# A change to a kernel

A Trainium2 kernel in raw Bass. Each change is traced through the code before it is run; then its result is given, and at the end why.

## The inputs

The reference program's inputs, by name, type and shape:

~~~text
L0_attn_x: float32 [2, 1024, 128]
L0_attn_Wq: float32 [128, 128]
L0_attn_bq: float32 [128]
L0_attn_Wk: float32 [128, 128]
L0_attn_bk: float32 [128]
L0_attn_Wv: float32 [128, 128]
L0_attn_bv: float32 [128]
L0_attn_Wo: float32 [128, 128]
L0_attn_bo: float32 [128]
L0_ffn_w_gate: float32 [352, 128]
L0_ffn_w_up: float32 [352, 128]
L0_ffn_w_down: float32 [128, 352]
~~~

## The kernel

This version passes the check below.

~~~python
from contextlib import ExitStack
import concourse.bass as bass
from concourse import mybir
ALU = mybir.AluOpType
ACT = mybir.ActivationFunctionType
AX = mybir.AxisListType
F32 = mybir.dt.float32
F32R = mybir.dt.float32r
BF16 = mybir.dt.bfloat16
I32 = mybir.dt.int32
P = 128
BLOCK = 16
PER_CHUNK = 4
CHUNK = PER_CHUNK * P
LN_EPS = 1e-5
SCALE_FLOOR = 1e-12
TIE = 1.0 + 2.0 ** -21
SHIFT = 2.0 ** 22
LEAST = 1.5 * 2.0 ** 22
NEG_HIGH, NEG_LOW = -9984.0, -16.0
RSQRT_MAGIC = 1597463007.0
def layer_kernel(nc, x, wq, bq, wk, bk, wv, bv, wo, bo, w_gate, w_up, w_down, out):
    batches, seq, d = x.shape
    inner = w_gate.shape[0]
    tiles = batches * seq // P
    per_batch = seq // P
    chunks = tiles // PER_CHUNK
    k_parts = -(-inner // P)
    padded = k_parts * P
    last_part = inner - (k_parts - 1) * P
    blocks_h = inner // BLOCK
    blocks_x = CHUNK // BLOCK
    e_scale = float(d) ** -0.5
    assert d == P and seq % CHUNK == 0
    x_rows = x.rearrange("b s d -> (b s) d").rearrange("(t p) d -> p t d", p=P)
    out_rows = out.rearrange("b s d -> (b s) d").rearrange("(t p) d -> p t d", p=P)
    order = [0, 1, 2, 3, 4, 7, 6, 8, 5, 9, 15, 10, 14, 11, 13, 12]
    steps = tiles + 3
    qkv_of_step = {0: [("xnT", 1), ("qT", 1)], 1: [("kT", 1), ("vT", 1)], 2: [("v", 1)],
                   3: [("xnT", 2), ("qT", 2)], 4: [("kT", 2), ("vT", 2)], 5: [("v", 2), ("xnT", 3)],
                   6: [("qT", 3), ("kT", 3)], 7: [("vT", 3)], 8: [("v", 3)]}
    low_of_step = {1: ("q", 1), 2: ("k", 1), 4: ("q", 2), 5: ("k", 2), 7: ("q", 3), 8: ("k", 3)}
    layer_norm_of_step = {1: 2, 4: 3}
    quantised_from_step = {1: 0, 2: 3, 3: 7}
    assert tiles == 16 and per_batch == 8 and sorted(order) == list(range(tiles))
    def keys_of(p):
        return order[p] % per_batch + 1
    def halves(p):
        return -(-keys_of(p) // 4)
    def quantised_chunk(i, part):
        return next((c for c, first in quantised_from_step.items() if first + part == i), None)
    fills = [(k, 0) for k in ("xnT", "qT", "kT", "vT", "v", "wgT", "wuT", "xqT")]
    for i in range(steps):
        if 1 <= i <= tiles:
            fills += [(f"pT{h}", i - 1) for h in range(halves(i - 1))]
        if 3 <= i <= tiles + 2:
            fills.append(("down", i - 3))
        if 2 <= i <= tiles + 1:
            fills.append(("hT", i - 2))
        if 1 <= i <= tiles:
            fills.append(("yT", i - 1))
        if i == 1:
            fills.append(("wdT", 0))
        fills += qkv_of_step.get(i, [])
        if quantised_chunk(i, 3) is not None:
            fills.append(("xqT", quantised_chunk(i, 3)))
    place = {key: n for n, key in enumerate(fills)}
    outs_of_step = [[t for t in range(tiles) if min(max(order.index(t) + 2, t + 4), steps - 1) == i] for i in range(steps)]
    out_order = [t for ts in outs_of_step for t in ts]
    with ExitStack() as ctx:
        def sb(name, shape, dt=F32):
            return ctx.enter_context(nc.sbuf_tensor(name, shape, dt))
        def sem(name):
            return ctx.enter_context(nc.semaphore(name))
        x_sb = sb("x_sb", [P, tiles, d])
        wq_sb, wk_sb, wv_sb, wo_sb = (sb(n, [P, d]) for n in ("wq_sb", "wk_sb", "wv_sb", "wo_sb"))
        bq_col, bk_col, bv_col, bq_scaled = (sb(n, [P, 1]) for n in ("bq_col", "bk_col", "bv_col", "bq_scaled"))
        bo_all = sb("bo_all", [P, d])
        w_raw = sb("w_raw", [P, 3, padded])
        w_norm = sb("w_norm", [P, 3, padded])
        w_magic = sb("w_magic", [P, 3, padded], BF16)
        w_q = sb("w_q", [P, 3, padded])
        w_T = sb("w_T", [P, 3, padded])
        w_high, w_low = sb("w_high", [P, 2, padded], F32R), sb("w_low", [P, 2, padded], F32R)
        xq_high, xq_low = sb("xq_high", [P, tiles * P], F32R), sb("xq_low", [P, tiles * P], F32R)
        q_high, q_low = sb("q_high", [P, tiles * P], F32R), sb("q_low", [P, tiles * P], F32R)
        k_high, k_low = sb("k_high", [P, tiles * P], F32R), sb("k_low", [P, tiles * P], F32R)
        w_stat = sb("w_stat", [P, 3, 4, padded // BLOCK])
        ident = sb("ident", [P, P])
        ident_bf = sb("ident_bf", [P, P], BF16)
        mask = sb("mask", [P, 2, P], BF16)
        stats = sb("stats", [P, tiles, 6])
        mean_var = sb("mean_var", [P, tiles, 2])
        neg_mean = sb("neg_mean", [P, tiles])
        var_eps = sb("var_eps", [P, tiles])
        rstd = sb("rstd", [P, 2, tiles])
        newton = sb("newton", [P, 2, tiles])
        xn = sb("xn", [P, tiles * d])
        xn_T = sb("xn_T", [P, 2, CHUNK])
        x_norm = sb("x_norm", [P, tiles * d])
        x_magic = sb("x_magic", [P, tiles * d], BF16)
        xq_T = sb("xq_T", [P, 2, CHUNK])
        x_stat = sb("x_stat", [P, chunks, 4, blocks_x])
        q_T = sb("q_T", [P, tiles * P])
        k_T = sb("k_T", [P, tiles * P])
        v_T = sb("v_T", [P, CHUNK])
        v_sb = sb("v_sb", [P, tiles * d])
        neg_max = sb("neg_max", [P, tiles])
        row_sum = sb("row_sum", [P, tiles])
        row_inv = sb("row_inv", [P, tiles])
        p_sb = sb("p_sb", [P, 2, seq])
        p_T = sb("p_T", [P, 2, seq])
        y_T = sb("y_T", [P, 2, P])
        z_sb = sb("z_sb", [P, tiles, d])
        ffn_sb = sb("ffn_sb", [P, 2, d])
        x_ffn = sb("x_ffn", [P, tiles, d])
        tanh_g = sb("tanh_g", [P, 2, inner])
        gated = sb("gated", [P, 2, inner])
        h_sb = sb("h_sb", [P, 2, inner])
        h_norm = sb("h_norm", [P, 2, inner])
        h_magic = sb("h_magic", [P, 2, inner], BF16)
        h_round = sb("h_round", [P, 2, inner])
        h_q = sb("h_q", [P, 2, padded])
        h_T = sb("h_T", [P, 2, padded])
        h_stat = sb("h_stat", [P, 2, 4, blocks_h])
        scores = ctx.enter_context(nc.psum_tensor("scores", [P, seq], F32))
        gate = ctx.enter_context(nc.psum_tensor("gate", [P, 512], F32))
        up = ctx.enter_context(nc.psum_tensor("up", [P, 512], F32))
        z_ps = ctx.enter_context(nc.psum_tensor("z_ps", [P, 512], F32))
        shared = [ctx.enter_context(nc.psum_tensor(f"shared{n}", [P, 512], F32)) for n in range(3)]
        w_low_done = sem("w_low_done")
        xq_low_done = sem("xq_low_done")
        qk_low_done = sem("qk_low_done")
        x_loaded = [sem(f"x_loaded{c}") for c in range(chunks)]
        ffn_weights_loaded = [sem(f"ffn_weights_loaded{n}") for n in range(3)]
        attn_weights_loaded = sem("attn_weights_loaded")
        bo_loaded = sem("bo_loaded")
        wo_loaded = sem("wo_loaded")
        cleared = sem("cleared")
        rows_cleared = sem("rows_cleared")
        constants_ready = sem("constants_ready")
        bank_filled = sem("bank_filled")
        bank_copied = sem("bank_copied")
        bias_scaled = sem("bias_scaled")
        stats_done = sem("stats_done")
        rstd_steps = sem("rstd_steps")
        xn_done = sem("xn_done")
        rstd_done = sem("rstd_done")
        scores_done = sem("scores_done")
        max_done = sem("max_done")
        exp_done = sem("exp_done")
        sum_inverted = sem("sum_inverted")
        z_done = sem("z_done")
        z_scaled = sem("z_scaled")
        gate_up_done = sem("gate_up_done")
        tanh_done = sem("tanh_done")
        gated_done = sem("gated_done")
        h_done = sem("h_done")
        xffn_done = sem("xffn_done")
        out_done = sem("out_done")
        stored = sem("stored")
        class Quant:
            def __init__(self, kind, src, norm, magic, rounded, q, stat, factor):
                self.src, self.norm, self.magic, self.rounded, self.q, self.stat = src, norm, magic, rounded, q, stat
                self.factor = factor
                self.amax_done = sem(f"{kind}_amax_done")
                self.scales_done = sem(f"{kind}_scales_done")
                self.inverse_done = sem(f"{kind}_inverse_done")
                self.normed_done = sem(f"{kind}_normed_done")
                self.magic_done = sem(f"{kind}_magic_done")
                self.sum_done = sem(f"{kind}_sum_done")
                self.rounded_done = sem(f"{kind}_rounded_done")
                self.quantised_done = sem(f"{kind}_quantised_done")
        def by_block(ap):
            return ap.rearrange("p (b j) -> p b j", j=BLOCK)
        def spread(ap, n):
            return ap.rearrange("p (b o) -> p b o", o=1).to_broadcast([P, n, BLOCK])
        wide = [padded, padded, inner]
        w_quant = Quant("w", [w_raw[:, n, :wide[n]] for n in range(3)], [w_norm[:, n, :wide[n]] for n in range(3)],
                        [w_magic[:, n, :wide[n]] for n in range(3)], [w_norm[:, n, :wide[n]] for n in range(3)],
                        [w_q[:, n, :wide[n]] for n in range(3)],
                        [[w_stat[:, n, k, :wide[n] // BLOCK] for k in range(4)] for n in range(3)], 1.0)
        def of_chunk(t):
            return [t[:, c * CHUNK:(c + 1) * CHUNK] for c in range(chunks)]
        x_quant = Quant("x", of_chunk(xn), of_chunk(x_norm), of_chunk(x_magic), of_chunk(x_norm), of_chunk(x_norm),
                        [[x_stat[:, c, k, :] for k in range(4)] for c in range(chunks)], 1.0)
        h_quant = Quant("h", [h_sb[:, i % 2, :] for i in range(tiles)], [h_norm[:, i % 2, :] for i in range(tiles)],
                        [h_magic[:, i % 2, :] for i in range(tiles)], [h_round[:, i % 2, :] for i in range(tiles)],
                        [h_q[:, i % 2, :inner] for i in range(tiles)],
                        [[h_stat[:, i % 2, k, :] for k in range(4)] for i in range(tiles)], 2.0)
        def tile_cols(t, i):
            return t[:, i * P:(i + 1) * P]
        block = ctx.enter_context(nc.Block())
        @block.sync
        def _(sp):
            for c in range(chunks):
                sp.dma_start(x_sb[:, c * PER_CHUNK:(c + 1) * PER_CHUNK, :],
                             x_rows[:, c * PER_CHUNK:(c + 1) * PER_CHUNK, :]).then_inc(x_loaded[c], 16)
                if c == 0:
                    for t, w in ((wq_sb, wq), (wk_sb, wk), (wv_sb, wv)):
                        sp.dma_start(t[:, :], w).then_inc(attn_weights_loaded, 16)
                    for t, b in ((bq_col, bq), (bk_col, bk), (bv_col, bv)):
                        sp.dma_start(t[:, :], b.rearrange("(p o) -> p o", o=1)).then_inc(attn_weights_loaded, 16)
                    sp.dma_start(wo_sb[:, :], wo).then_inc(wo_loaded, 16)
            sp.dma_start(bo_all[:, :], bo.rearrange("(o n) -> o n", o=1).to_broadcast([P, d])).then_inc(bo_loaded, 16)
            for n, t in enumerate(out_order):
                sp.wait_ge(out_done, n + 1)
                sp.dma_start(out_rows[:, t, :], x_ffn[:, t, :]).then_inc(stored, 16)
            sp.wait_ge(stored, 16 * tiles)
        @block.gpsimd
        def _(pool):
            pool.memset(w_q[:, 2, inner:padded], 0.0).then_inc(cleared, 1)
            pool.memset(h_q[:, :, inner:padded], 0.0).then_inc(cleared, 1)
            pool.memset(ident[:, :], 0.0).then_inc(cleared, 1)
            pool.memset(ident_bf[:, :], 0.0).then_inc(cleared, 1)
            pool.memset(mask[:, :, :], 0.0).then_inc(cleared, 1)
            pool.wait_ge(cleared, 5)
            for t in (ident, ident_bf):
                pool.affine_select(out=t[:, :], in_=t[:, :], compare_op=ALU.not_equal, fill=1.0, base=0,
                                   pattern=[[-1, P]], channel_multiplier=1).then_inc(constants_ready, 1)
            for n, value in enumerate((NEG_HIGH, NEG_LOW)):
                pool.affine_select(out=mask[:, n, :], in_=mask[:, n, :], compare_op=ALU.is_ge, fill=value, base=0,
                                   pattern=[[-1, P]], channel_multiplier=1).then_inc(constants_ready, 1)
            def normalise(q, j):
                pool.wait_ge(q.inverse_done, j + 1)
                if q is h_quant and j >= 2:
                    pool.wait_ge(q.rounded_done, j - 1)
                n = q.stat[j][2].shape[1]
                pool.tensor_tensor(by_block(q.norm[j]), by_block(q.src[j]), spread(q.stat[j][2], n),
                                   ALU.mult).then_inc(q.normed_done, 1)
            def dequantise(q, j):
                pool.wait_ge(q.rounded_done, j + 1)
                if q is h_quant and j >= 2:
                    pool.wait_ge(bank_filled, place[("hT", j - 2)] + 1)
                n = q.stat[j][3].shape[1]
                pool.tensor_tensor(by_block(q.q[j]), by_block(q.rounded[j]), spread(q.stat[j][3], n),
                                   ALU.mult).then_inc(q.quantised_done, 1)
            def add_ffn(i):
                pool.wait_ge(bank_copied, place[("down", i)] + 1)
                pool.tensor_tensor(x_ffn[:, i, :], ffn_sb[:, i % 2, :], x_sb[:, i, :],
                                   ALU.add).then_inc(xffn_done, 1)
            def layer_norm(c):
                pool.wait_ge(rstd_done, 1)
                for t in range(c * PER_CHUNK, (c + 1) * PER_CHUNK):
                    pool.tensor_scalar(tile_cols(xn, t), x_sb[:, t, :], neg_mean[:, t:t + 1], rstd[:, 1, t:t + 1],
                                       ALU.add, ALU.mult).then_inc(xn_done, 1)
            def low_part(low, full, high, key, done):
                pool.wait_ge(bank_copied, place[key] + 1)
                pool.tensor_tensor(low, full, high.bitcast(F32), ALU.subtract).then_inc(done, 1)
            def low_weights(n, key):
                low_part(w_low[:, n, :], w_T[:, n, :], w_high[:, n, :], (key, 0), w_low_done)
            def low_xq(c):
                cols = slice(c * CHUNK, (c + 1) * CHUNK)
                low_part(xq_low[:, cols], xq_T[:, c % 2, :], xq_high[:, cols], ("xqT", c), xq_low_done)
            def low_qk(which, c):
                cols = slice(c * CHUNK, (c + 1) * CHUNK)
                if which == "q":
                    low_part(q_low[:, cols], q_T[:, cols], q_high[:, cols], ("qT", c), qk_low_done)
                else:
                    low_part(k_low[:, cols], k_T[:, cols], k_high[:, cols], ("kT", c), qk_low_done)
            normalise(w_quant, 0)
            normalise(w_quant, 1)
            normalise(x_quant, 0)
            dequantise(w_quant, 0)
            dequantise(w_quant, 1)
            dequantise(x_quant, 0)
            low_qk("q", 0)
            low_qk("k", 0)
            low_weights(0, "wgT")
            low_weights(1, "wuT")
            layer_norm(1)
            low_xq(0)
            normalise(w_quant, 2)
            for i in range(steps):
                if 1 <= i <= tiles:
                    dequantise(h_quant, i - 1)
                if i >= 3:
                    add_ffn(i - 3)
                if i < tiles:
                    normalise(h_quant, i)
                if quantised_chunk(i, 0) is not None:
                    normalise(x_quant, quantised_chunk(i, 0))
                if quantised_chunk(i, 2) is not None:
                    dequantise(x_quant, quantised_chunk(i, 2))
                if i == 0:
                    dequantise(w_quant, 2)
                if quantised_chunk(i, 3) is not None:
                    low_xq(quantised_chunk(i, 3))
                if i in layer_norm_of_step:
                    layer_norm(layer_norm_of_step[i])
                if i in low_of_step:
                    low_qk(*low_of_step[i])
        @block.scalar
        def _(act):
            for n, w in enumerate((w_gate, w_up)):
                whole = (k_parts - 1) * P
                act.dma_start(w_raw[:, n, 0:whole].rearrange("p (t k) -> p t k", k=d),
                              w[0:whole, :].rearrange("(t p) k -> p t k", p=P)).then_inc(ffn_weights_loaded[n], 16)
                act.dma_start(w_raw[0:last_part, n, whole:padded], w[whole:inner, :]).then_inc(ffn_weights_loaded[n], 16)
            act.dma_start(w_raw[:, 2, 0:inner], w_down).then_inc(ffn_weights_loaded[2], 16)
            def empty(key, dst, src=slice(0, CHUNK), func=ACT.Copy, high=None, **kw):
                n = place[key]
                act.wait_ge(bank_filled, n + 1)
                if high is not None:
                    act.activation(high, shared[n % 3][:, src], func, **kw)
                act.activation(dst, shared[n % 3][:, src], func, **kw).then_inc(bank_copied, 1)
            def magic(q, j):
                act.wait_ge(q.normed_done, j + 1)
                if q is h_quant and j >= 2:
                    act.wait_ge(q.rounded_done, j - 1)
                act.activation(q.magic[j], q.norm[j], ACT.Abs, scale=SHIFT).then_inc(q.magic_done, 1)
            def empty_qkv(kind, c):
                cols = slice(c * CHUNK, (c + 1) * CHUNK)
                if kind == "xnT":
                    empty(("xnT", c), xn_T[:, c % 2, :])
                if kind == "qT":
                    empty(("qT", c), q_T[:, cols], func=ACT.Relu, high=q_high[:, cols], bias=bq_scaled[:, :],
                          scale=e_scale)
                if kind == "kT":
                    empty(("kT", c), k_T[:, cols], func=ACT.Relu, high=k_high[:, cols], bias=bk_col[:, :])
                if kind == "vT":
                    empty(("vT", c), v_T[:, :], func=ACT.Relu, bias=bv_col[:, :])
                if kind == "v":
                    empty(("v", c), v_sb[:, cols])
            act.wait_ge(attn_weights_loaded, 16 * 6)
            act.activation(bq_scaled[:, :], bq_col[:, :], ACT.Copy, scale=e_scale).then_inc(bias_scaled, 1)
            act.wait_ge(bias_scaled, 1)
            empty_qkv("xnT", 0)
            magic(w_quant, 0)
            magic(w_quant, 1)
            empty_qkv("qT", 0)
            magic(x_quant, 0)
            empty_qkv("kT", 0)
            empty_qkv("vT", 0)
            empty_qkv("v", 0)
            empty(("wgT", 0), w_T[:, 0, :], slice(0, padded), high=w_high[:, 0, :])
            empty(("wuT", 0), w_T[:, 1, :], slice(0, padded), high=w_high[:, 1, :])
            empty(("xqT", 0), xq_T[:, 0, :], high=xq_high[:, 0:CHUNK])
            for i in range(steps):
                if 1 <= i <= tiles:
                    p = i - 1
                    if p >= 2:
                        act.wait_ge(bank_filled, place[("yT", p - 2)] + 1)
                    for h in range(halves(p)):
                        width = min(keys_of(p) * P - h * 512, 512)
                        empty((f"pT{h}", p), p_T[:, p % 2, h * 512:h * 512 + width], slice(0, width))
                if 3 <= i <= tiles + 2:
                    j = i - 3
                    if j >= 2:
                        act.wait_ge(xffn_done, j - 1)
                    empty(("down", j), ffn_sb[:, j % 2, :], slice(0, P))
                if i < tiles:
                    width = keys_of(i) * P
                    act.wait_ge(max_done, i + 1)
                    if i >= 2:
                        act.wait_ge(bank_filled, place[(f"pT{halves(i - 2) - 1}", i - 2)] + 1)
                    act.activation(p_sb[:, i % 2, :width], scores[:, :width], ACT.Exp, bias=neg_max[:, i:i + 1],
                                   scale=1.0, accum_out=row_sum[:, i:i + 1]).then_inc(exp_done, 1)
                    act.wait_ge(gate_up_done, i + 1)
                    if i >= 2:
                        act.wait_ge(gated_done, i - 1)
                    act.activation(tanh_g[:, i % 2, :], gate[:, :inner], ACT.Tanh, scale=0.5).then_inc(tanh_done, 1)
                if 1 <= i <= tiles:
                    magic(h_quant, i - 1)
                if quantised_chunk(i, 1) is not None:
                    magic(x_quant, quantised_chunk(i, 1))
                if i == 0:
                    magic(w_quant, 2)
                if 2 <= i <= tiles + 1:
                    j = i - 2
                    if j >= 2:
                        act.wait_ge(bank_filled, place[("down", j - 2)] + 1)
                    empty(("hT", j), h_T[:, j % 2, :], slice(0, padded))
                if 1 <= i <= tiles:
                    p = i - 1
                    if p >= 2:
                        act.wait_ge(z_done, p - 1)
                    empty(("yT", p), y_T[:, p % 2, :], slice(0, P))
                if i == 1:
                    empty(("wdT", 0), w_T[:, 2, :], slice(0, padded))
                for kind, c in qkv_of_step.get(i, []):
                    empty_qkv(kind, c)
                if quantised_chunk(i, 3) is not None:
                    c = quantised_chunk(i, 3)
                    cols = slice(c * CHUNK, (c + 1) * CHUNK)
                    if c >= 2:
                        act.wait_ge(xq_low_done, c - 1)
                    empty(("xqT", c), xq_T[:, c % 2, :], high=xq_high[:, cols])
        @block.vector
        def _(dve):
            def block_max(q, j):
                dve.tensor_reduce(q.stat[j][0], by_block(q.src[j]), AX.X, ALU.max,
                                  apply_absolute_value=True).then_inc(q.amax_done, 1)
            def layer_stats(first, last):
                for c in range(first // PER_CHUNK, last // PER_CHUNK):
                    dve.wait_ge(x_loaded[c], 16)
                    for t in range(c * PER_CHUNK, (c + 1) * PER_CHUNK):
                        dve.bn_stats(stats[:, t, :], x_sb[:, t, :]).then_inc(stats_done, 1)
                for t in range(first, last):
                    dve.wait_ge(stats_done, last + first if first == 0 else 2 * first + (last - first))
                    dve.bn_aggr(mean_var[:, t, :], stats[:, t, :]).then_inc(stats_done, 1)
                dve.wait_ge(stats_done, 2 * last)
                base = 0 if first == 0 else 12
                cols = slice(first, last)
                v, half = var_eps[:, cols], newton[:, 0, cols]
                count = [base]
                def then(ins, fill=None):
                    count[0] += 1
                    ins.then_inc(rstd_steps, 1)
                    if fill is not None and first == 0:
                        dve.wait_ge(ffn_weights_loaded[fill], 32 if fill < 2 else 16)
                        block_max(w_quant, fill)
                    dve.wait_ge(rstd_steps, count[0])
                then(dve.tensor_scalar(v, mean_var[:, cols, 1], LN_EPS, None, ALU.add))
                then(dve.tensor_scalar(half.bitcast(I32), v.bitcast(I32), 1, None, ALU.logical_shift_right))
                then(dve.tensor_scalar(rstd[:, 0, cols].bitcast(I32), half.bitcast(I32), -1.0, RSQRT_MAGIC,
                                       ALU.mult, ALU.add))
                for k in range(3):
                    y, new = rstd[:, k % 2, cols], rstd[:, (k + 1) % 2, cols]
                    then(dve.tensor_tensor(newton[:, 0, cols], y, y, ALU.mult), fill=k)
                    then(dve.scalar_tensor_tensor(newton[:, 1, cols], newton[:, 0, cols], -0.5, v, ALU.mult, ALU.mult))
                    then(dve.scalar_tensor_tensor(new, newton[:, 1, cols], 1.5, y, ALU.add, ALU.mult))
                if first > 0:
                    dve.tensor_scalar(neg_mean[:, cols], mean_var[:, cols, 0], -1.0, None,
                                      ALU.mult).then_inc(rstd_done, 1)
            def layer_norm(c):
                for t in range(c * PER_CHUNK, (c + 1) * PER_CHUNK):
                    dve.tensor_scalar(tile_cols(xn, t), x_sb[:, t, :], mean_var[:, t, 0:1], rstd[:, 1, t:t + 1],
                                      ALU.subtract, ALU.mult).then_inc(xn_done, 1)
            def block_scales(q, j):
                amax, larger, inverse, negative = q.stat[j]
                f = q.factor
                dve.wait_ge(q.amax_done, j + 1)
                dve.tensor_scalar(larger, amax, TIE / 6.0, TIE * SCALE_FLOOR * f, ALU.mult,
                                  ALU.max).then_inc(q.scales_done, 1)
                if q is h_quant and j >= 2:
                    dve.wait_ge(q.quantised_done, j - 1)
                dve.tensor_scalar(negative, amax, -1.0 / (6.0 * f), -SCALE_FLOOR, ALU.mult,
                                  ALU.min).then_inc(q.scales_done, 1)
            def block_inverse(q, j):
                dve.wait_ge(q.scales_done, 2 * j + 1)
                dve.reciprocal(q.stat[j][2], q.stat[j][1]).then_inc(q.inverse_done, 1)
            def add_magic(q, j):
                dve.wait_ge(q.magic_done, j + 1)
                if q is h_quant and j >= 2:
                    dve.wait_ge(q.quantised_done, j - 1)
                dve.scalar_tensor_tensor(q.rounded[j], q.magic[j], LEAST, q.norm[j], ALU.max,
                                         ALU.add).then_inc(q.sum_done, 1)
            def take_magic(q, j):
                dve.wait_ge(q.sum_done, j + 1)
                dve.scalar_tensor_tensor(q.rounded[j], q.magic[j], LEAST, q.rounded[j], ALU.max,
                                         ALU.subtract).then_inc(q.rounded_done, 1)
            dve.memset(w_raw[last_part:P, 0:2, (k_parts - 1) * P:padded], 0.0).then_inc(rows_cleared, 1)
            dve.wait_ge(rows_cleared, 1)
            layer_stats(0, PER_CHUNK)
            layer_norm(0)
            block_scales(w_quant, 0)
            block_scales(w_quant, 1)
            block_inverse(w_quant, 0)
            block_inverse(w_quant, 1)
            dve.wait_ge(xn_done, PER_CHUNK)
            block_max(x_quant, 0)
            block_scales(x_quant, 0)
            block_scales(w_quant, 2)
            block_inverse(x_quant, 0)
            block_inverse(w_quant, 2)
            add_magic(w_quant, 0)
            add_magic(w_quant, 1)
            take_magic(w_quant, 0)
            take_magic(w_quant, 1)
            add_magic(x_quant, 0)
            take_magic(x_quant, 0)
            layer_stats(PER_CHUNK, tiles)
            for i in range(steps):
                if 2 <= i <= tiles + 1:
                    p = i - 2
                    dve.reciprocal(row_inv[:, p:p + 1], row_sum[:, p:p + 1]).then_inc(sum_inverted, 1)
                if i < tiles:
                    dve.wait_ge(scores_done, i + 1)
                    dve.tensor_reduce(neg_max[:, i:i + 1], scores[:, :keys_of(i) * P], AX.X, ALU.max,
                                      negate=True).then_inc(max_done, 1)
                if 2 <= i <= tiles + 1:
                    dve.wait_ge(sum_inverted, p + 1)
                    dve.wait_ge(z_done, p + 1)
                    if p == 0:
                        dve.wait_ge(bo_loaded, 16)
                    dve.scalar_tensor_tensor(z_sb[:, order[p], :], z_ps[:, :d], row_inv[:, p:p + 1], bo_all[:, :],
                                             ALU.mult, ALU.add).then_inc(z_scaled, 1)
                for t in outs_of_step[i]:
                    dve.wait_ge(z_scaled, order.index(t) + 1)
                    dve.wait_ge(xffn_done, t + 1)
                    dve.scalar_tensor_tensor(x_ffn[:, t, :], z_sb[:, t, :], 0.0, x_ffn[:, t, :],
                                             ALU.max, ALU.add).then_inc(out_done, 1)
                if i == 0:
                    add_magic(w_quant, 2)
                    take_magic(w_quant, 2)
                if i < tiles:
                    dve.wait_ge(tanh_done, i + 1)
                    dve.scalar_tensor_tensor(gated[:, i % 2, :], tanh_g[:, i % 2, :], 1.0, gate[:, :inner],
                                             ALU.add, ALU.mult).then_inc(gated_done, 1)
                if 1 <= i <= tiles:
                    add_magic(h_quant, i - 1)
                if i < tiles:
                    dve.wait_ge(gated_done, i + 1)
                    if i >= 2:
                        dve.wait_ge(h_quant.normed_done, i - 1)
                    dve.tensor_tensor(h_sb[:, i % 2, :], up[:, :inner], gated[:, i % 2, :],
                                      ALU.mult).then_inc(h_done, 1)
                if 1 <= i <= tiles:
                    take_magic(h_quant, i - 1)
                if quantised_chunk(i, 1) is not None:
                    add_magic(x_quant, quantised_chunk(i, 1))
                if i < tiles:
                    dve.wait_ge(h_done, i + 1)
                    block_max(h_quant, i)
                if quantised_chunk(i, 1) is not None:
                    take_magic(x_quant, quantised_chunk(i, 1))
                c = quantised_chunk(i, 0)
                if c is not None:
                    dve.wait_ge(xn_done, (c + 1) * PER_CHUNK)
                    block_max(x_quant, c)
                if i < tiles:
                    block_scales(h_quant, i)
                if c is not None:
                    block_scales(x_quant, c)
                if i < tiles:
                    block_inverse(h_quant, i)
                if c is not None:
                    block_inverse(x_quant, c)
        @block.tensor
        def _(pe):
            def bank(key):
                n = place[key]
                if n >= 3:
                    pe.wait_ge(bank_copied, n - 2)
                return shared[n % 3]
            def copied(key):
                pe.wait_ge(bank_copied, place[key] + 1)
            def transposes(key, src, parts):
                out_bank = bank(key)
                for k in range(parts):
                    last = pe.transpose(out_bank[:, k * P:(k + 1) * P], src[:, k * P:(k + 1) * P], ident[:, :])
                last.then_inc(bank_filled, 1)
            def split_product(dst, a, a_high, a_low, b, b_high, b_low, split, stop):
                if not split:
                    return pe.matmul(dst, a, b, start=True, stop=stop)
                pe.matmul(dst, a_low, b_high, start=True, stop=False)
                pe.matmul(dst, a_high, b_low, start=False, stop=False)
                return pe.matmul(dst, a_high, b_high, start=False, stop=stop)
            def fill_qkv(kind, c):
                cols = slice(c * CHUNK, (c + 1) * CHUNK)
                if kind == "xnT":
                    pe.wait_ge(xn_done, (c + 1) * PER_CHUNK)
                    transposes(("xnT", c), xn[:, cols], PER_CHUNK)
                elif kind == "v":
                    copied(("vT", c))
                    transposes(("v", c), v_T, PER_CHUNK)
                else:
                    if kind == "qT" and c == 0:
                        pe.wait_ge(attn_weights_loaded, 16 * 6)
                    if kind == "qT":
                        copied(("xnT", c))
                    w = {"qT": wq_sb, "kT": wk_sb, "vT": wv_sb}[kind]
                    pe.matmul(bank((kind, c))[:, :], w[:, :], xn_T[:, c % 2, :], start=True,
                              stop=True).then_inc(bank_filled, 1)
            def fill_xq(c):
                pe.wait_ge(x_quant.quantised_done, c + 1)
                transposes(("xqT", c), x_norm[:, c * CHUNK:(c + 1) * CHUNK], PER_CHUNK)
            pe.wait_ge(constants_ready, 4)
            def fill_weights(key, n):
                pe.wait_ge(w_quant.quantised_done, n + 1)
                transposes((key, 0), w_q[:, n, :], k_parts)
            for kind in ("xnT", "qT", "kT", "vT", "v"):
                fill_qkv(kind, 0)
            fill_weights("wgT", 0)
            fill_weights("wuT", 1)
            fill_xq(0)
            for i in range(steps):
                if 1 <= i <= tiles:
                    p = i - 1
                    pe.wait_ge(exp_done, p + 1)
                    for h in range(halves(p)):
                        transposes((f"pT{h}", p), p_sb[:, p % 2, h * 512:(h + 1) * 512], min(keys_of(p) - 4 * h, 4))
                if 2 <= i <= tiles + 1:
                    p = i - 2
                    copied(("yT", p))
                    if p == 0:
                        pe.wait_ge(wo_loaded, 16)
                    if p >= 1:
                        pe.wait_ge(z_scaled, p)
                    pe.matmul(z_ps[:, :d], y_T[:, p % 2, :], wo_sb[:, :], start=True, stop=True).then_inc(z_done, 1)
                if 3 <= i <= tiles + 2:
                    j = i - 3
                    copied(("wdT", 0))
                    copied(("hT", j))
                    down_bank = bank(("down", j))
                    for k in range(k_parts):
                        rows = P if k < k_parts - 1 else last_part
                        mm = pe.matmul(down_bank[:, :d], h_T[:rows, j % 2, k * P:(k + 1) * P],
                                       w_T[:rows, 2, k * P:(k + 1) * P], start=(k == 0), stop=(k == k_parts - 1))
                    mm.then_inc(bank_filled, 1)
                if i < tiles:
                    t, width = order[i], keys_of(i) * P
                    copied(("kT", t // PER_CHUNK))
                    if width > P:
                        pe.wait_ge(qk_low_done, 2 * (t // PER_CHUNK + 1))
                    if i >= 1:
                        pe.wait_ge(exp_done, i)
                    for h in range(halves(i)):
                        end = min(width, (h + 1) * 512)
                        first_key = t // per_batch * seq
                        keys = slice(first_key + h * 512, first_key + end)
                        split_product(scores[:, h * 512:end], tile_cols(q_T, t), tile_cols(q_high, t),
                                      tile_cols(q_low, t), k_T[:, keys], k_high[:, keys], k_low[:, keys],
                                      end - h * 512 >= 2 * P, h < halves(i) - 1)
                    diagonal = scores[:, width - P:width]
                    pe.matmul(diagonal, ident_bf[:, :], mask[:, 0, :], start=False, stop=False)
                    pe.matmul(diagonal, ident_bf[:, :], mask[:, 1, :], start=False, stop=True).then_inc(scores_done, 1)
                    copied(("wuT", 0))
                    copied(("xqT", i // PER_CHUNK))
                    if i >= 1:
                        pe.wait_ge(h_done, i)
                    split = i not in (0, PER_CHUNK)
                    if split:
                        pe.wait_ge(w_low_done, 2)
                        pe.wait_ge(xq_low_done, i // PER_CHUNK + 1)
                    for n, dst in enumerate((gate, up)):
                        mm = split_product(dst[:, :inner], xq_T[:, i // PER_CHUNK % 2, :P], tile_cols(xq_high, i),
                                           tile_cols(xq_low, i), w_T[:, n, :inner], w_high[:, n, :inner],
                                           w_low[:, n, :inner], split, True)
                    mm.then_inc(gate_up_done, 1)
                if 2 <= i <= tiles + 1:
                    j = i - 2
                    pe.wait_ge(h_quant.quantised_done, j + 1)
                    transposes(("hT", j), h_q[:, j % 2, :], k_parts)
                if 1 <= i <= tiles:
                    p = i - 1
                    copied((f"pT{halves(p) - 1}", p))
                    copied(("v", order[p] // PER_CHUNK))
                    y_bank = bank(("yT", p))
                    for k in range(keys_of(p)):
                        mm = pe.matmul(y_bank[:, :P], tile_cols(v_sb, order[p] // per_batch * per_batch + k),
                                       p_T[:, p % 2, k * P:(k + 1) * P], start=(k == 0), stop=(k == keys_of(p) - 1))
                    mm.then_inc(bank_filled, 1)
                if i == 1:
                    fill_weights("wdT", 2)
                for kind, c in qkv_of_step.get(i, []):
                    fill_qkv(kind, c)
                if quantised_chunk(i, 3) is not None:
                    fill_xq(quantised_chunk(i, 3))
_INS = ['L0_attn_x', 'L0_attn_Wq', 'L0_attn_bq', 'L0_attn_Wk', 'L0_attn_bk', 'L0_attn_Wv', 'L0_attn_bv',
        'L0_attn_Wo', 'L0_attn_bo', 'L0_ffn_w_gate', 'L0_ffn_w_up', 'L0_ffn_w_down']
def kernel(**inputs):
    import numpy as _np
    import concourse.bacc as _bacc
    from concourse import mybir as _mybir
    from concourse.bass_utils import run_bass_kernel_spmd as _run
    nc = _bacc.Bacc("TRN2", target_bir_lowering=False, num_devices=1)
    arrays, args = {}, []
    for name in _INS:
        a = _np.ascontiguousarray(inputs[name])
        arrays[f"in_{name}_dram"] = a
        args.append(nc.dram_tensor(f"in_{name}_dram", a.shape, _mybir.dt.from_np(a.dtype), kind="ExternalInput").ap())
    x = inputs['L0_attn_x']
    args.append(nc.dram_tensor("out_0_dram", tuple(x.shape), _mybir.dt.from_np(_np.dtype('float32')),
                               kind="ExternalOutput").ap())
    layer_kernel(nc, *args)
    r = _run(nc, [arrays], core_ids=[0])
    return r.results[0]["out_0_dram"]
~~~

## The check

Each version is built for the chip and then run in the instruction-level simulator with its race detector on. The run must end, and the outputs must be finite and agree with the reference within bounds. A version can fail by a data race, a semaphore race, a deadlock, NaN or inf, wrong values, a read of memory that it has not written, or a refusal by the build. The simulator fills memory that was never written with NaN and refuses most reads of bytes that still belong to an earlier tile.

## Change 1, to the kernel above

~~~diff
--- before.py
+++ after.py
@@ -19,6 +19,8 @@
 LEAST = 1.5 * 2.0 ** 22
 NEG_HIGH, NEG_LOW = -9984.0, -16.0
 RSQRT_MAGIC = 1597463007.0
+NEG = 10000.0
+SAFE_SCORE = 9800.0
 def layer_kernel(nc, x, wq, bq, wk, bk, wv, bv, wo, bo, w_gate, w_up, w_down, out):
     batches, seq, d = x.shape
     inner = w_gate.shape[0]
@@ -39,6 +41,7 @@
     qkv_of_step = {0: [("xnT", 1), ("qT", 1)], 1: [("kT", 1), ("vT", 1)], 2: [("v", 1)],
                    3: [("xnT", 2), ("qT", 2)], 4: [("kT", 2), ("vT", 2)], 5: [("v", 2), ("xnT", 3)],
                    6: [("qT", 3), ("kT", 3)], 7: [("vT", 3)], 8: [("v", 3)]}
+    bound_of_step = {9: [("gram", 0)], 10: [("bound", 0)]}
     low_of_step = {1: ("q", 1), 2: ("k", 1), 4: ("q", 2), 5: ("k", 2), 7: ("q", 3), 8: ("k", 3)}
     layer_norm_of_step = {1: 2, 4: 3}
     quantised_from_step = {1: 0, 2: 3, 3: 7}
@@ -61,7 +64,7 @@
             fills.append(("yT", i - 1))
         if i == 1:
             fills.append(("wdT", 0))
-        fills += qkv_of_step.get(i, [])
+        fills += qkv_of_step.get(i, []) + bound_of_step.get(i, [])
         if quantised_chunk(i, 3) is not None:
             fills.append(("xqT", quantised_chunk(i, 3)))
     place = {key: n for n, key in enumerate(fills)}
@@ -72,6 +75,13 @@
             return ctx.enter_context(nc.sbuf_tensor(name, shape, dt))
         def sem(name):
             return ctx.enter_context(nc.semaphore(name))
+        ones = sb("ones", [P, P])
+        squares = sb("squares", [P, 2, P])
+        bound_parts = sb("bound_parts", [P, 4])
+        bound_sums = sb("bound_sums", [P, 4])
+        bound = sb("bound", [P, 4])
+        scores_safe = sb("scores_safe", [P, 1], I32)
+        q_now = sb("q_now", [P, P])
         x_sb = sb("x_sb", [P, tiles, d])
         wq_sb, wk_sb, wv_sb, wo_sb = (sb(n, [P, d]) for n in ("wq_sb", "wk_sb", "wv_sb", "wo_sb"))
         bq_col, bk_col, bv_col, bq_scaled = (sb(n, [P, 1]) for n in ("bq_col", "bk_col", "bv_col", "bq_scaled"))
@@ -158,6 +168,26 @@
         h_done = sem("h_done")
         xffn_done = sem("xffn_done")
         out_done = sem("out_done")
+        ones_ready = sem("ones_ready")
+        gram_squared = sem("gram_squared")
+        bias_squared = sem("bias_squared")
+        bound_steps = sem("bound_steps")
+        all_cleared = sem("all_cleared")
+        all_mask_ready = sem("all_mask_ready")
+        all_q_ready = sem("all_q_ready")
+        all_scores_done = sem("all_scores_done")
+        all_masked = sem("all_masked")
+        all_max_done = sem("all_max_done")
+        all_exp_done = sem("all_exp_done")
+        all_p_turned = sem("all_p_turned")
+        all_p_copied = sem("all_p_copied")
+        all_y_done = sem("all_y_done")
+        all_y_copied = sem("all_y_copied")
+        all_z_done = sem("all_z_done")
+        all_inverted = sem("all_inverted")
+        all_z_scaled = sem("all_z_scaled")
+        all_out_done = sem("all_out_done")
+        all_stored = sem("all_stored")
         stored = sem("stored")
         class Quant:
             def __init__(self, kind, src, norm, magic, rounded, q, stat, factor):
@@ -190,6 +220,18 @@
                         [[h_stat[:, i % 2, k, :] for k in range(4)] for i in range(tiles)], 2.0)
         def tile_cols(t, i):
             return t[:, i * P:(i + 1) * P]
+        all_mask = x_norm[:, 0:2 * seq - P]
+        assert 2 * seq - P <= tiles * d
+        def redo_all(engine, program):
+            engine.wait_ge(bound_steps, 5)
+            safe = engine.value_load(scores_safe[0:1, 0:1])
+            with engine.If(safe < 1):
+                engine.wait_ge(stored, 16 * tiles)
+                program()
+        def redo_tiles(engine, one_tile):
+            for batch in range(batches):
+                with engine.Fori(0, per_batch) as t:
+                    one_tile(batch, t, t + batch * per_batch)
         block = ctx.enter_context(nc.Block())
         @block.sync
         def _(sp):
@@ -205,7 +247,7 @@
             sp.dma_start(bo_all[:, :], bo.rearrange("(o n) -> o n", o=1).to_broadcast([P, d])).then_inc(bo_loaded, 16)
             for n, t in enumerate(out_order):
                 sp.wait_ge(out_done, n + 1)
-                sp.dma_start(out_rows[:, t, :], x_ffn[:, t, :]).then_inc(stored, 16)
+                sp.dma_start(out_rows[:, t, :], z_sb[:, t, :]).then_inc(stored, 16)
             sp.wait_ge(stored, 16 * tiles)
         @block.gpsimd
         def _(pool):
@@ -215,6 +257,25 @@
             pool.memset(ident_bf[:, :], 0.0).then_inc(cleared, 1)
             pool.memset(mask[:, :, :], 0.0).then_inc(cleared, 1)
             pool.wait_ge(cleared, 5)
+            def bound_scores():
+                from_weights, from_bias = 1.001 * 1.25 ** 3 * d ** 2, 5.0 ** 3
+                pool.wait_ge(bank_copied, place[("bound", 0)] + 1)
+                b4, both = bound[:, 0:2], bound_sums[:, 0:2]
+                pool.tensor_tensor(b4, bound_sums[:, 2:4], bound_sums[:, 2:4], ALU.mult).then_inc(bound_steps, 1)
+                pool.wait_ge(bound_steps, 1)
+                pool.tensor_scalar(b4, b4, from_bias / from_weights, None, ALU.mult).then_inc(bound_steps, 1)
+                pool.wait_ge(bound_steps, 2)
+                pool.tensor_tensor(b4, b4, both, ALU.add).then_inc(bound_steps, 1)
+                pool.wait_ge(bound_steps, 3)
+                pool.tensor_tensor(bound[:, 2:3], bound[:, 0:1], bound[:, 1:2], ALU.mult).then_inc(bound_steps, 1)
+                pool.wait_ge(bound_steps, 4)
+                pool.tensor_scalar(scores_safe[:, :], bound[:, 2:3], (SAFE_SCORE / e_scale) ** 4 / from_weights ** 2, None,
+                                   ALU.is_le).then_inc(bound_steps, 1)
+            def pool_redo():
+                pool.memset(all_mask[:, :], 0.0).then_inc(all_cleared, 1)
+                pool.wait_ge(all_cleared, 1)
+                pool.affine_select(out=all_mask[:, :], in_=all_mask[:, :], compare_op=ALU.is_ge, fill=-NEG, base=seq - P,
+                                   pattern=[[-1, 2 * seq - P]], channel_multiplier=1).then_inc(all_mask_ready, 1)
             for t in (ident, ident_bf):
                 pool.affine_select(out=t[:, :], in_=t[:, :], compare_op=ALU.not_equal, fill=1.0, base=0,
                                    pattern=[[-1, P]], channel_multiplier=1).then_inc(constants_ready, 1)
@@ -258,6 +319,7 @@
                     low_part(q_low[:, cols], q_T[:, cols], q_high[:, cols], ("qT", c), qk_low_done)
                 else:
                     low_part(k_low[:, cols], k_T[:, cols], k_high[:, cols], ("kT", c), qk_low_done)
+            pool.memset(ones[:, :], 1.0).then_inc(ones_ready, 1)
             normalise(w_quant, 0)
             normalise(w_quant, 1)
             normalise(x_quant, 0)
@@ -290,6 +352,12 @@
                     layer_norm(layer_norm_of_step[i])
                 if i in low_of_step:
                     low_qk(*low_of_step[i])
+                if ("gram", 0) in bound_of_step.get(i, []):
+                    pool.tensor_tensor(bound_parts[:, 2:3], bq_col[:, :], bq_col[:, :], ALU.mult).then_inc(bias_squared, 1)
+                    pool.tensor_tensor(bound_parts[:, 3:4], bk_col[:, :], bk_col[:, :], ALU.mult).then_inc(bias_squared, 1)
+                if i == steps - 6:
+                    bound_scores()
+            redo_all(pool, pool_redo)
         @block.scalar
         def _(act):
             for n, w in enumerate((w_gate, w_up)):
@@ -386,6 +454,32 @@
                     if c >= 2:
                         act.wait_ge(xq_low_done, c - 1)
                     empty(("xqT", c), xq_T[:, c % 2, :], high=xq_high[:, cols])
+                for key in bound_of_step.get(i, []):
+                    if key == ("gram", 0):
+                        n = place[key]
+                        act.wait_ge(bank_filled, n + 1)
+                        act.activation(squares[:, 0, :], shared[n % 3][:, 0:P], ACT.Square,
+                                       accum_out=bound_parts[:, 0:1]).then_inc(gram_squared, 1)
+                        act.activation(squares[:, 1, :], shared[n % 3][:, P:2 * P], ACT.Square,
+                                       accum_out=bound_parts[:, 1:2]).then_inc(bank_copied, 1)
+                    else:
+                        empty(key, bound_sums[:, :], slice(0, 4))
+            def act_tile(batch, t, n):
+                act.activation(q_now[:, :], q_T[:, bass.ds(n * P, P)], ACT.Copy).then_inc(all_q_ready, 1)
+                act.wait_ge(all_max_done, n + 1)
+                act.activation(p_sb[:, 1, :], p_sb[:, 0, :], ACT.Exp, bias=neg_max[:, 0:1], scale=1.0,
+                               accum_out=row_sum[:, 0:1]).then_inc(all_exp_done, 1)
+                act.wait_ge(all_p_turned, n + 1)
+                for h in range(seq // 512):
+                    act.activation(p_T[:, 0, h * 512:(h + 1) * 512], shared[h][:, :], ACT.Copy).then_inc(all_p_copied, 1)
+                act.wait_ge(all_y_done, n + 1)
+                act.activation(y_T[:, 0, :], shared[2][:, 0:P], ACT.Copy).then_inc(all_y_copied, 1)
+                act.wait_ge(all_out_done, n + 1)
+                act.dma_start(out_rows[:, bass.ds(n, 1), :], z_sb[:, bass.ds(n, 1), :]).then_inc(all_stored, 16)
+            def act_redo():
+                redo_tiles(act, act_tile)
+                act.wait_ge(all_stored, 16 * tiles)
+            redo_all(act, act_redo)
         @block.vector
         def _(dve):
             def block_max(q, j):
@@ -489,7 +583,7 @@
                 for t in outs_of_step[i]:
                     dve.wait_ge(z_scaled, order.index(t) + 1)
                     dve.wait_ge(xffn_done, t + 1)
-                    dve.scalar_tensor_tensor(x_ffn[:, t, :], z_sb[:, t, :], 0.0, x_ffn[:, t, :],
+                    dve.scalar_tensor_tensor(z_sb[:, t, :], z_sb[:, t, :], 0.0, x_ffn[:, t, :],
                                              ALU.max, ALU.add).then_inc(out_done, 1)
                 if i == 0:
                     add_magic(w_quant, 2)
@@ -527,6 +621,25 @@
                     block_inverse(h_quant, i)
                 if c is not None:
                     block_inverse(x_quant, c)
+            def dve_tile(batch, t, n):
+                dve.wait_ge(all_scores_done, n + 1)
+                dve.tensor_tensor(p_sb[:, 0, :], scores[:, :], all_mask[:, bass.ds(seq - P - t * P, seq)],
+                                  ALU.add).then_inc(all_masked, 1)
+                dve.wait_ge(all_masked, n + 1)
+                dve.tensor_reduce(neg_max[:, 0:1], p_sb[:, 0, :], AX.X, ALU.max, negate=True).then_inc(all_max_done, 1)
+                dve.wait_ge(all_exp_done, n + 1)
+                dve.reciprocal(row_inv[:, 0:1], row_sum[:, 0:1]).then_inc(all_inverted, 1)
+                dve.wait_ge(all_inverted, n + 1)
+                dve.wait_ge(all_z_done, n + 1)
+                dve.scalar_tensor_tensor(squares[:, 0, :], z_ps[:, :d], row_inv[:, 0:1], bo_all[:, :],
+                                         ALU.mult, ALU.add).then_inc(all_z_scaled, 1)
+                dve.wait_ge(all_z_scaled, n + 1)
+                dve.scalar_tensor_tensor(z_sb[:, bass.ds(n, 1), :], squares[:, 0:1, :], 0.0, x_ffn[:, bass.ds(n, 1), :],
+                                         ALU.max, ALU.add).then_inc(all_out_done, 1)
+            def dve_redo():
+                dve.wait_ge(all_mask_ready, 1)
+                redo_tiles(dve, dve_tile)
+            redo_all(dve, dve_redo)
         @block.tensor
         def _(pe):
             def bank(key):
@@ -648,6 +761,37 @@
                     fill_qkv(kind, c)
                 if quantised_chunk(i, 3) is not None:
                     fill_xq(quantised_chunk(i, 3))
+                for key in bound_of_step.get(i, []):
+                    if key == ("gram", 0):
+                        gram_bank = bank(key)
+                        pe.matmul(gram_bank[:, 0:P], wq_sb[:, :], wq_sb[:, :], start=True, stop=True)
+                        pe.matmul(gram_bank[:, P:2 * P], wk_sb[:, :], wk_sb[:, :], start=True, stop=True).then_inc(bank_filled, 1)
+                    else:
+                        pe.wait_ge(gram_squared, 1)
+                        copied(("gram", 0))
+                        pe.wait_ge(bias_squared, 2)
+                        pe.wait_ge(ones_ready, 1)
+                        pe.matmul(bank(key)[:, 0:4], ones[:, :], bound_parts[:, :], start=True,
+                                  stop=True).then_inc(bank_filled, 1)
+            def pe_tile(batch, t, n):
+                pe.wait_ge(all_q_ready, n + 1)
+                for h in range(seq // 512):
+                    keys = slice(batch * seq + h * 512, batch * seq + (h + 1) * 512)
+                    mm = pe.matmul(scores[:, h * 512:(h + 1) * 512], q_now[:, :], k_T[:, keys], start=True, stop=True)
+                mm.then_inc(all_scores_done, 1)
+                pe.wait_ge(all_exp_done, n + 1)
+                for k in range(per_batch):
+                    turned = pe.transpose(shared[k // 4][:, k % 4 * P:(k % 4 + 1) * P], p_sb[:, 1, k * P:(k + 1) * P],
+                                          ident[:, :])
+                turned.then_inc(all_p_turned, 1)
+                pe.wait_ge(all_p_copied, seq // 512 * (n + 1))
+                for k in range(per_batch):
+                    mm = pe.matmul(shared[2][:, :P], tile_cols(v_sb, batch * per_batch + k),
+                                   p_T[:, 0, k * P:(k + 1) * P], start=(k == 0), stop=(k == per_batch - 1))
+                mm.then_inc(all_y_done, 1)
+                pe.wait_ge(all_y_copied, n + 1)
+                pe.matmul(z_ps[:, :d], y_T[:, 0, :], wo_sb[:, :], start=True, stop=True).then_inc(all_z_done, 1)
+            redo_all(pe, lambda: redo_tiles(pe, pe_tile))
 _INS = ['L0_attn_x', 'L0_attn_Wq', 'L0_attn_bq', 'L0_attn_Wk', 'L0_attn_bk', 'L0_attn_Wv', 'L0_attn_bv',
         'L0_attn_Wo', 'L0_attn_bo', 'L0_ffn_w_gate', 'L0_ffn_w_up', 'L0_ffn_w_down']
 def kernel(**inputs):
~~~

### Trace

1. The hunks, in order.
 - Constants `NEG` and `SAFE_SCORE`. A schedule `bound_of_step = {9: gram, 10: bound}`.
 - `fills` gains gram and bound after the qkv keys and before the `xqT` key of the same step.
 - Seven small SBUF tensors, from `ones` to `q_now`, and twenty semaphores.
 - `all_mask` aliases `x_norm`. Helpers `redo_all` and `redo_tiles` are added.
 - The store source changes from `x_ffn` to `z_sb`, and DVE's last op writes `z_sb`.
 - Pool: `ones` memset, bias squares at step 9, `bound_scores` at step 13, conditional redo.
 - ACT: gram and bound emptied after the `xqT` block of a step, then redo.
 - DVE: redo. PE: gram and bound filled after `fill_xq`, then redo.

2. Space. Of the new tensors, `ones` is 512 B per partition, `squares` 1024, `q_now` 512, and the rest 52. That is about 2.1 KiB. No exact total is formed here. With an inner near 336 the old tensors come to roughly 202,000 B of the about 208 KiB that remain after the DMA scratch. No overflow is indicated.

3. Output through `z_sb`. The line is `dve.scalar_tensor_tensor(z_sb[:, t, :], z_sb[:, t, :], 0.0, x_ffn[:, t, :], ALU.max, ALU.add)`. Could it read before its inputs exist? `dve.wait_ge(z_scaled, order.index(t) + 1)` and `dve.wait_ge(xffn_done, t + 1)` stand in front. Output and input coincide exactly element by element. The store waits on `out_done`, counted in `out_order`. This closes.

4. Bank numbers, counted by hand. The first list has 8 keys, 0 to 7. The running totals after steps 0 to 8 are 10, 15, 19, 26, 32, 39, 47, 53, 58. The halves of p = 0 to 10 are 1,1,1,1,2,2,2,1,2,1,2. Step 9 adds pT0, pT1 (p=8), down 6, hT 7, yT 8 and gram, so gram is 63 and the total is 64. Step 10 adds pT0 (p=9) 64, down 7 at 65, hT 8 at 66, yT 9 at 67, then bound at 68. Does step 10 also have an `xqT`? `quantised_chunk(10, 3)` needs first + 3 = 10, and `quantised_from_step` has 3: 7. So ("xqT", 3) gets place 69. Step 11 has p=10, `order[10]` = 15, 8 keys and two halves: pT0 is 70 and pT1 is 71.

5. Gram, step 9. No `xqT` falls there. PE fills `shared[0]` (63 % 3) after `bank_copied >= 61`. ACT waits for `bank_filled >= 64`, squares both halves, and increments `bank_copied` only on the second. The first square has its own `gram_squared`. PE's bound matmul waits for `gram_squared`, `copied(("gram", 0))`, `bias_squared >= 2` and `ones_ready`. All four columns of `bound_parts` and all of `ones` are therefore written first. Pool's bias squares read `bq_col` and `bk_col` after its own `low_qk` waits, which follow ACT's `attn_weights_loaded` wait. This closes.

6. Step 10: does issue order match `place`? On PE, `fill_xq(3)` is issued before the new loop, so ("xqT", 3) is physically the 69th fill although its place is 69 (the 70th), and bound is the 70th. On ACT likewise, `empty(("xqT", c), ...)` comes before `empty(key, bound_sums[:, :], slice(0, 4))`. The numbering is swapped against execution on both engines.

7. Does the swap deadlock? PE for xqT 3 needs `bank_copied >= 67` and writes `shared[0]`, raising `bank_filled` to 69. For bound it needs `bank_copied >= 66` and writes `shared[2]`, raising it to 70. ACT waits for `bank_filled >= 70` before emptying xqT 3. PE reaches 70 without needing that copy, because bound waits only on gram, bias and ones. ACT then empties xqT (`bank_copied` 69) and bound (70). There is no cycle.

8. Can a consumer be misled? Pool's `bound_scores` waits for `bank_copied >= 69`, which the xqT copy alone meets. But pool ran `low_xq(3)` at step 10, waiting for 70, before step 13. PE's gate matmul uses `copied(("xqT", 3))`, that is 70. Neither is harmed.

9. Bank reuse. At step 11 PE waits `exp_done >= 11`, whose Exp ACT issued earlier in step 10. pT0, place 70, needs `bank_copied >= 68` and uses `shared[1]`. pT1, place 71, uses `shared[71 % 3] = shared[2]` and waits through `pe.wait_ge(bank_copied, n - 2)` for 69. Bank 2's previous owner is bound, place 68. Under the numbering, 69 should mean that bound has been emptied. In execution the 69th increment is the xqT 3 copy, and bound's copy makes 70.

10. Is the bound read ordered before the pT1 write by anything else? ACT's order after the xqT copy is wait `bank_filled >= 69` (already met), then the Copy of `shared[2][:, 0:4]`. PE, on seeing 69, transposes four parts into `shared[2][:, 0:512]`, covering those columns. No PE wait between them asks for 70: the exp wait predates it, and `copied(("pT1", 10))` comes later. ACT's next wait on pT0 does not hold PE back. The write and the read of the same bank are unordered. The skill's PSUM page says that a TensorE write together with a ScalarE access to one bank and quadrant raises a collision, and that colliding readers mostly get wrong data.

11. Is the overlap near in time as well? The xqT copy's completion releases PE while ACT's next instruction is the bound copy. If PE is already parked on pT1's wait, the two start together. Even where timing spares it, no semaphore chain orders them.

12. Redo. It is skipped when `scores_safe` is 1. Engines wait for `bound_steps >= 5`, the last increment after the int32 flag is written, and pool's chain waits 1 to 4 between dependent ops. The behaviour of `value_load`, `If` and `Fori` in the builder is not shown, so nothing rests on it. The redo's entry waits for `stored`, after all main output.

13. Weighing. The one definite fault is the swap of ("bound", 0) and ("xqT", 3) at step 10, which lets pT1 of p=10 overwrite `shared[2]` while ACT may still read bound. It exists on every schedule as a missing order and is met during the main pass, before any redo. A spoiled bound, and possibly a needless redo, would follow it. The forecast is a data race on a PSUM bank. A builder refusal of the control flow is the lesser possibility.

Verdict before the run: it fails with a data race (chance of passing: 6 in 100).

### Result

The version failed with a data race.

~~~text
PsumBankConflict: PSUM bank conflict (core 0): PE WRITE(shared2) and the earlier Activation READ(shared2) both use PSUM bank 7, partitions 0-31, and nothing orders them: the earlier instruction is Activation instruction #130 and engine PE is only synchronized with Activation instructions through #129.
Prior Instruction I-636 : ACT Activation wait:S[bank_filled]>=69 out=[dt.float32@bound_sums_set:[[4, 128], [1, 4]]] in=[dt.float32@shared2_set:[[512, 128], [1, 4]], 0, 1, 0] func=ActivationFunctionType.Copy  update:S[bank_copied]++1
Current Instruction I-2131 :  PE Matmult wait:S[bank_copied]>=69 out=[dt.float32@shared2_set:[[512, 128], [1, 128]]] in=[dt.float32@ident_set:[[128, 128], [1, 128]], dt.float32@p_sb_set+512:[[2048, 128], [1, 128]]] start_tensor_calc=True stop_tensor_calc=True is_transpose=True tile_size=(128, 128) tile_position=(0, 0) 
~~~

## Trying a fix

Steps 9 and 10 found this fault. The READ of `shared2` guarded by `bank_filled` >= 69 is the bound copy, ACT #130. #129 is the `xqT` 3 copy, whose increment meets `bank_copied` >= 69, where PE's transpose for `pT1` of p=10 waits.

~~~diff
--- before.py
+++ after.py
@@ -65,7 +65,8 @@
         if i == 1:
             fills.append(("wdT", 0))
-        fills += qkv_of_step.get(i, []) + bound_of_step.get(i, [])
+        fills += qkv_of_step.get(i, [])
         if quantised_chunk(i, 3) is not None:
             fills.append(("xqT", quantised_chunk(i, 3)))
+        fills += bound_of_step.get(i, [])
     place = {key: n for n, key in enumerate(fills)}
     outs_of_step = [[t for t in range(tiles) if min(max(order.index(t) + 2, t + 4), steps - 1) == i] for i in range(steps)]
~~~

With `fills` in the issue order of PE and ACT, `xqT` 3 takes place 68 in `shared[2]` and bound place 69 in `shared[0]`. `pT1`, place 71, waits for copy 69, now its bank's owner; down 8, place 72, waits for 70, the bound copy. Gram stays at 63 and no count or space changes. The remaining risk is a fault in `value_load`, `If` or the redo that the first stop hid. Chance of passing: 87 in 100.

The patched version passed the check.

The pass confirms that the patched order satisfies the race detector and that the outputs agree; the patched version was not run on a chip. The words "no count or space changes" before the run are too broad: the number of fills and the space stay, but the copy count that names `xqT` 3 goes from 70 to 69 and the one that names bound from 69 to 70. The patch cures the fault by making count and bank agree again, with no new wait and no part of the change given up. The printed schedule has no other step where a bound key meets an `xqT` key. A pass does not show whether the redo branch was entered, so that branch remains unproven.

## Why change 1 failed

The rule that decides the case comes from the code: `bank_copied` is a plain count, so a threshold taken from `place` names a particular copy only while `fills` lists the keys in the order in which PE and ACT issue them. Before the change, the list of every step matched that order, and the bank-reuse wait in `bank` relies on that agreement.

On a chip the read can be spoiled: the Trainium skill's PSUM page says that a TensorE write colliding with a ScalarE read of one bank and quadrant raises an error and mostly gives the reader wrong data. Whether the two overlap in time there was not measured.

The trace in hindsight. Steps 6, 9 and 10 decided it, and they hold: the swapped places, the wait that the wrong copy meets and the unguarded read. The forecast of a data race on a PSUM bank was borne out.

Step 2 gives "roughly 202,000 B"; with its own assumed inner of 336, the old tensors sum to 204,080 B. The estimate rests on a guessed `inner`, and its conclusion stands because the build raised no space error.

Steps 7 and 8 hold from the code. Step 12 left open how the builder treats the control flow; both versions were built and run, so the build accepts it. The pass of the patched version showed no second fault in what that run executed.

To carry over. When a change adds entries to a list whose positions serve as semaphore counts and bank numbers, compare the list order with the issue order on both the filling and the emptying engine, in every step where the new entries meet existing ones.
